# A change to a kernel

A Trainium2 kernel in Tile for eight cores. Each change is traced through the code before it is run; then its result is given, and at the end why.

## The inputs

From the reference program:

~~~python
kernel_name = 'mk_seq_preln_d1_jaxref_r8_a8cc95'
~~~

The reference program's inputs, by name, type and shape, before any split over the cores:

~~~text
L0_attn_x: bfloat16 [1, 2048, 256]
L0_attn_w_qkv: bfloat16 [384, 256]
L0_attn_w_proj: bfloat16 [256, 256]
L0_attn_q_gain: bfloat16 [16]
L0_ffn_w_router: bfloat16 [256, 8]
L0_ffn_w1: bfloat16 [8, 256, 176]
L0_ffn_w2: bfloat16 [8, 176, 256]
L0_ffn_w3: bfloat16 [8, 256, 176]
L0_ffn_ws1: bfloat16 [256, 352]
L0_ffn_ws2: bfloat16 [352, 256]
L0_ffn_ws3: bfloat16 [256, 352]
~~~

## The kernel

This version passes the check below. Parts that the changes do not touch are left out, as marked.

~~~python
import numpy as np
import ml_dtypes
import concourse.bass as bass
import concourse.tile as tile
from concourse import mybir
F32 = mybir.dt.float32
BF16 = mybir.dt.bfloat16
F16 = mybir.dt.float16
ACT = mybir.ActivationFunctionType
ALU = mybir.AluOpType
AX = mybir.AxisListType
T, D, H, KV, HD = 2048, 256, 16, 4, 16
E, F, FS = 8, 176, 352
HID = E * F + FS
NHT = 14
RMS_EPS = 1.1920929e-07
LN_EPS = 1e-5
SHIFT = 10.0
GMAX = 2.4
NEG = -30000.0
class Bank:
    def __init__(self, cls):
        self.cls, self.idx, self.left = cls, None, 0
class Direct:
    def __init__(self):
        self.turn = 0
    def op(self, eng, dur, fn, r=(), w=(), banks=(), pr=0.0, cols=0):
        for b in banks:
            if b.idx is None:
                b.idx = 3 + self.turn
                self.turn = (self.turn + 1) % 3
        fn()
class Sched:
    LAT = {"PE": 0, "DVE": 70, "ACT": 95, "POOL": 70}
    def __init__(self, nm, ns):
        self.ops, self.writer, self.readers = [], {}, {}
        self.free = {"m": list(range(nm)), "s": list(range(ns))}
        self.at, self.warm, self.first, self.guard = {}, None, 1e9, None
    def load(self, name, t):
        self.at[name] = t
    def op(self, eng, dur, fn, r=(), w=(), banks=(), pr=0.0, cols=0):
        o = dict(eng=eng, dur=dur, fn=fn, pr=(pr, len(self.ops)), deps={}, t0=0, banks=list(banks), cols=cols, end=None, attn=False, give=None)
        for x in r:
            if x in self.writer:
                o["deps"][self.writer[x]] = True
            if x in self.at:
                o["t0"] = max(o["t0"], self.at[x])
            self.readers.setdefault(x, []).append(len(self.ops))
        for x in list(w) + list(banks):
            if x in self.at:
                o["t0"] = max(o["t0"], self.at[x])
            raw = x in banks
            if x in self.writer:
                o["deps"].setdefault(self.writer[x], raw)
            for k in self.readers.get(x, ()):
                if k != len(self.ops):
                    o["deps"].setdefault(k, False)
            self.writer[x], self.readers[x] = len(self.ops), []
        for b in banks:
            b.left += 1
        self.ops.append(o)
    def run(self):
        now = {"PE": 0.0, "DVE": 0.0, "ACT": 0.0, "POOL": 0.0}
        todo = {e: [k for k, o in enumerate(self.ops) if o["eng"] == e] for e in now}
        order, ticks, release = [], {}, []
        t = 0.0
        while any(todo.values()):
            release.sort(key=lambda q: q[0])
            while release and release[0][0] <= t:
                _, b = release.pop(0)
                self.free[b.cls].append(b.idx)
            nxt = [q[0] for q in release]
            for e in now:
                if now[e] > t:
                    nxt.append(now[e])
                    continue
                best, soon = None, []
                for k in todo[e]:
                    o = self.ops[k]
                    if best is not None and self.ops[best]["pr"] <= o["pr"]:
                        continue
                    ready = o["t0"]
                    for d, raw in o["deps"].items():
                        p = self.ops[d]
                        if p["end"] is None:
                            ready = None
                            break
                        lat = (self.LAT[e] if raw else 0) if p["eng"] == e else 185
                        ready = max(ready, p["end"] + lat)
                    if ready is None:
                        continue
                    need = [b for b in o["banks"] if b.idx is None]
                    if need and not self.free[need[0].cls]:
                        rel = [q[0] for q in release if q[1].cls == need[0].cls]
                        if not rel:
                            continue
                        ready = max(ready, min(rel))
                    if ready > t:
                        nxt.append(ready)
                        soon.append((o["pr"], ready))
                        continue
# ... lines 102 to 118 left out
                for b in o["banks"]:
                    if b.idx is None:
                        b.idx = self.free[b.cls].pop(0)
                dur = o["dur"]
                if e == "PE":
                    tk = int(t // 3413)
                    dur = dur / (2.0 if ticks.get(tk - 1, 0) >= 3060 else 1.2)
                    ticks[tk] = ticks.get(tk, 0) + o["cols"]
                if o["attn"]:
                    self.first = min(self.first, t)
                o["end"] = now[e] = t + dur
                nxt.append(now[e])
                order.append((t, best))
                if o["give"]:
                    release.append((now[e] + 200, o["give"]))
                    nxt.append(now[e] + 200)
                for b in o["banks"]:
                    b.left -= 1
                    if b.left == 0:
                        release.append((now[e], b))
                        nxt.append(now[e])
            nxt = [q for q in nxt if q > t]
            assert nxt or not any(todo.values()), "scheduler stuck"
            if nxt:
                t = min(nxt)
        for _, k in sorted(order, key=lambda q: q[0]):
            if isinstance(k, tuple):
                k[0](k[1])
            else:
                if self.guard and self.ops[k]["attn"]:
                    self.guard()
                    self.guard = None
                self.ops[k]["fn"]()
        return max(o["end"] for o in self.ops)
def input_shard_spec():
    return {}
def _rope():
    inv = (np.float32(1.0) / np.float32(10000.0) ** (np.arange(0, HD, 2, dtype=np.float32) / np.float32(HD))).astype(np.float32)
    fr = np.outer(np.arange(T, dtype=np.float32), inv).astype(np.float32)
    c, s = np.cos(fr).astype(np.float32), np.sin(fr).astype(np.float32)
    return np.concatenate([c, c, s, -s], axis=1)
def kernel(tc, ins, outs):
    nc = tc.nc
# ... lines 162 to 181 left out
    blob = np.concatenate([qtab_np.reshape(8, 128, 64), ktab_np.reshape(8, 128, 64), np.ascontiguousarray(ma).view(np.float32).reshape(8, 128, 64)], axis=2)
# ... lines 183 to 189 left out
    ET = mybir.EngineType
    with ExitStack() as st:
        cst = st.enter_context(tc.tile_pool(name="cst", bufs=1))
        psp = st.enter_context(tc.tile_pool(name="psp", bufs=1, space=bass.MemoryType.PSUM))
        NS, NM = 2, 3
        ps = [psp.tile([128, 1024], F32, name=f"ps{i}") for i in range(NS)]
        pm = [psp.tile([128, 512], F32, name=f"pm{i}") for i in range(NM)]
        pm.append(psp.tile([128, 512], F32, name="pm3"))
        pm += [ps[1][:, 0:512], ps[1][:, 512:1024]]
        py = pm[3][:, 0:272].rearrange("p (h d) -> p h d", h=16)
        w_sb = cst.tile([128, 3, 256], BF16, name="w_sb")
        x_k = cst.tile([128, 2, 256], BF16, name="x_k")
        x_own = cst.tile([128, 2, 256], BF16, name="x_own")
        cids = cst.tile([128, 320], F16, name="cids")
        idh = cids[:, 0:128]
        idb = cids[:, 128:256].bitcast(BF16)
        mbs = cids[:, 256:320].rearrange("p (g j) -> p g j", g=4)
        idf = cst.tile([128, 128], F32, name="idf")
        blob = cst.tile([128, 192], F32, name="blob")
# ... lines 209 to 211 left out
        gq = cst.tile([128, 16], BF16, name="gq")
        wp_sb = cst.tile([128, 2, 256], BF16, name="wp_sb")
        wr_sb = cst.tile([128, 2, 8], BF16, name="wr_sb")
        sel_sb = cst.tile([9, NHT * 128], BF16, name="sel_sb")
        w1_sb = cst.tile([128, 2, NHT * 128], BF16, name="w1_sb")
        w3_sb = cst.tile([128, 2, NHT * 128], BF16, name="w3_sb")
        w2_sb = cst.tile([128, NHT, 256], BF16, name="w2_sb")
        wv = wqkv.rearrange("(t p) d -> p t d", p=128)
        xv = x.rearrange("(b p c) d -> c p b d", b=2, p=128, c=8)
        with tc.manual_schedule(engines={ET.SP}):
# ... lines 222 to 230 left out
        S = Sched(NM, NS)
# ... lines 232 to 234 left out
        def T(shape, dt=F32):
            uid[0] += 1
            return cst.tile(shape, dt, name=f"t{uid[0]}")
        def V(bank, shape, dt=F32):
            t = (ps if bank.cls == "s" else pm)[bank.idx]
            ap = t[:] if dt == F32 else t[:].bitcast(dt)
            n = 1
            for q in shape:
                n *= q
            ap = ap[:, 0:n]
            if len(shape) == 1:
                return ap
            names = "abcd"[:len(shape)]
            return ap.rearrange(f"p ({' '.join(names)}) -> p {' '.join(names)}", **dict(zip(names[1:], shape[1:])))
        def dve(n, fn, mode=1, **kw):
            S.op("DVE", 66 + n / (0.96 * mode), fn, **kw)
        def act(n, fn, psum=True, ptr=0, **kw):
            S.op("ACT", (50 if psum else 93) + 0.833 * n + 93 * ptr, fn, **kw)
        def pool(dur, fn, **kw):
            S.op("POOL", dur, fn, **kw)
        def pe(cols, fn, kpart=1.0, **kw):
            S.op("PE", sum(max(c, 30) for c in cols), fn, cols=sum(cols) * kpart, **kw)
        v, a, p, te = nc.vector, nc.scalar, nc.gpsimd, nc.tensor
        tt, ts, stt = v.tensor_tensor, v.tensor_scalar, v.scalar_tensor_tensor
        def table(name, w, **kw):
            S.op("ACT", 1283, lambda: a.preload_act_table_set(name), w=w, **kw)
        def rsqrt(o, n, name, pr, tab="tab6"):
            act(n, lambda: a.activation(out=o, in_=o, func=ACT.Ln), psum=False, r=[name, tab], w=[name], pr=pr)
            act(n, lambda: a.activation(out=o, in_=o, func=ACT.Exp, scale=-0.5), psum=False, r=[name, tab], w=[name], pr=pr)
        ones = T([128, 128], BF16)
        ks, vs, kts = T([128, 256], F16), T([128, 136], F16), T([128, 256], F16)
        scrap = T([1, 16], F16)
        kva, vva = T([128, 8, 256], F16), T([128, 8, 136], F16)
        qpad = [T([128, 4, 4, 32], F16) for _ in range(2)]
        QTb = [[T([128, 4, 128], F16) for _ in range(4)] for _ in range(2)]
# ... lines 270 to 272 left out
        WT = [T([128, 2, 128], BF16) for _ in range(3)]
# ... lines 274 to 282 left out
        ks4 = ks.rearrange("p (i h d) -> p i h d", i=2, h=4)
        vs4 = vs.rearrange("p (i h d) -> p i h d", i=2, h=4)
        for i, val in enumerate((1.0, 0.5, -0.5)):
            dve(1, lambda i=i, val=val: v.memset(c3[:, i:i + 1], val), w=["c3"], pr=-50)
        dve(128, lambda: v.memset(ks[:], 0.0), w=["ks"], pr=-50)
        dve(8, lambda: v.memset(ks4[:, :, :, 16:17], 1.0), w=["ks"], pr=-50)
        dve(8, lambda: v.memset(vs4[:, :, :, 16:17], 1.0), w=["vs"], pr=-50)
        for h in range(4):
            dve(256, lambda h=h: v.memset(QTb[0][h][:], 0.0), w=[f"QTb0{h}"], pr=-50)
        pool(450, lambda: p.memset(qpad[0][:], 0.0), w=["qpad0"], pr=-50)
        pool(450, lambda: p.memset(qpad[1][:], 0.0), w=["qpad1"], pr=-50)
        for b in range(2):
            pool(80, lambda b=b: p.memset(cb[b][:, 8:16], 0.5 if b == 0 else 1.0), w=[f"cb{b}"], pr=-49)
        class Ternary:
            def __init__(self, src, n, nm, tok, pr, diag_act=True, late=0):
                q2 = 2 * n
                sv = src.rearrange("p t (g k) -> p (t g) k", g=2)
                self.nm = nm
                sb, sf, s3 = T([128, q2], BF16), T([128, q2]), T([128, 3, q2])
                self.a, self.q, self.dg = T([128, q2, 128], BF16), T([128, q2, 128], BF16), T([128, q2, 128], BF16)
                dve(256 * n, lambda: v.tensor_reduce(out=sf[:], in_=sv, axis=AX.X, op=ALU.add, apply_absolute_value=True), r=[tok], w=[nm + "sf"], pr=pr)
                dve(4, lambda: ts(out=sb[:], in0=sf[:], scalar1=1.0 / 128, scalar2=1e-8, op0=ALU.mult, op1=ALU.max), r=[nm + "sf"], w=[nm + "sb"], pr=pr)
                dve(12, lambda: tt(out=s3[:], in0=sb[:, None, :].to_broadcast([128, 3, q2]), in1=c3[:, :, None].to_broadcast([128, 3, q2]), op=ALU.mult), r=[nm + "sb", "c3"], w=[nm + "s3"], pr=pr)
                for i in range(q2):
                    pi = pr + late * (i // 2)
                    S.op("DVE", 163, lambda i=i: ts(out=self.a[:, i, :], in0=sv[:, i, :], scalar1=s3[:, 1, i:i + 1], scalar2=None, op0=ALU.is_gt),
                         r=[tok, nm + "s3"], w=[f"{nm}a{i}"], pr=pi)
                    S.op("DVE", 163, lambda i=i: ts(out=self.q[:, i, :], in0=sv[:, i, :], scalar1=s3[:, 2, i:i + 1], scalar2=-1.0, op0=ALU.is_lt, op1=ALU.mult),
                         r=[tok, nm + "s3"], w=[f"{nm}q{i}"], pr=pi)
                    if diag_act:
                        S.op("ACT", 293, lambda i=i: a.mul(out=self.dg[:, i, :], in_=idb, mul=s3[:, 0, i:i + 1]), r=["cids", nm + "s3"], w=[f"{nm}d{i}"], pr=pi)
                    else:
                        pool(300, lambda i=i: p.tensor_scalar(out=self.dg[:, i, :], in0=idb, scalar1=s3[:, 0, i:i + 1], scalar2=None, op0=ALU.mult),
                             r=["cids", nm + "s3"], w=[f"{nm}d{i}"], pr=pi)
            def transpose(self, bank, u, pr):
                def f():
                    pt = V(bank, (2, 128))
                    for k in range(2):
                        te.matmul(out=pt[:, k, :], lhsT=self.a[:, 2 * u + k, :], rhs=self.dg[:, 2 * u + k, :], start=True, stop=False)
                        te.matmul(out=pt[:, k, :], lhsT=self.q[:, 2 * u + k, :], rhs=self.dg[:, 2 * u + k, :], start=False, stop=True)
                pe([128] * 4, f, r=[f"{self.nm}{x}{2 * u + k}" for x in "aqd" for k in range(2)], banks=[bank], pr=pr)
        def w_rows(tn, t, pr, u=0, cp="ACT"):
            bk = Bank("m")
            tn.transpose(bk, u, pr)
            if cp == "ACT":
                act(256, lambda: a.copy(out=WT[t][:], in_=V(bk, (2, 128))), banks=[bk], w=[f"WT{t}"], pr=pr)
            else:
                dve(256, lambda: v.tensor_copy(out=WT[t][:], in_=V(bk, (2, 128))), banks=[bk], w=[f"WT{t}"], pr=pr)
        def centred(src, tok, mv, dst, cols, nm, pr, cp, prc=None):
            bs, xc = T([128, 6]), T([128, 256], F16)
            dve(256, lambda: v.bn_stats(out=bs[:], in_=src), r=[tok], w=[nm + "bs"], pr=pr)
            dve(6, lambda: v.bn_aggr(out=mv, in_=bs[:]), r=[nm + "bs"], w=[nm + "mv"], pr=pr)
            S.op("DVE", 230, lambda: ts(out=xc[:], in0=src, scalar1=mv[:, 0:1], scalar2=None, op0=ALU.subtract), r=[tok, nm + "mv"], w=[nm + "xc"], pr=pr)
            bx = Bank("m")
            pe([128] * 2, lambda: [te.transpose(out=V(bx, (2, 128), F16)[:, k, :], in_=xc[:, 128 * k:128 * (k + 1)], identity=idh) for k in range(2)],
               r=[nm + "xc", "cids"], banks=[bx], pr=pr)
            f = lambda e_: (lambda: e_(out=dst[:, :, cols], in_=V(bx, (2, 128), F16)))
            if cp == "ACT":
                act(256, f(a.copy), banks=[bx], w=[nm + "xT"], pr=pr)
            else:
                dve(256, f(v.tensor_copy), mode=2, banks=[bx], w=[nm + "xT"], pr=pr)
        def rope_ops(eng, dst, src, tab, n, hh, nm, r, w, banks, pr, tabtok):
            ra, rb = T([128, n, hh, 16]), T([128, n, hh, 16])
            N = n * hh * 16
            cc = tab[:, :, None, 0:16].to_broadcast([128, n, hh, 16])
            s1 = tab[:, :, None, 16:24].to_broadcast([128, n, hh, 8])
            s2 = tab[:, :, None, 24:32].to_broadcast([128, n, hh, 8])
            E_ = {"DVE": v, "POOL": p}[eng]
            d = (lambda q: 66 + q / 0.96) if eng == "DVE" else (lambda q: 140 + 2.11 * q)
            S.op(eng, d(N), lambda: E_.tensor_tensor(out=ra[:], in0=src(), in1=cc, op=ALU.mult), r=r + [tabtok], w=[nm + "ra"], banks=banks, pr=pr)
            S.op(eng, d(N / 2), lambda: E_.tensor_tensor(out=rb[:, :, :, 0:8], in0=src()[:, :, :, 8:16], in1=s1, op=ALU.mult), r=r + [tabtok], w=[nm + "rb1"], banks=banks, pr=pr)
            S.op(eng, d(N / 2), lambda: E_.tensor_tensor(out=rb[:, :, :, 8:16], in0=src()[:, :, :, 0:8], in1=s2, op=ALU.mult), r=r + [tabtok], w=[nm + "rb2"], banks=banks, pr=pr)
            S.op(eng, d(N), lambda: E_.tensor_tensor(out=dst, in0=ra[:], in1=rb[:], op=ALU.add), r=[nm + "ra", nm + "rb1", nm + "rb2"], w=w, pr=pr)
        def kv_own(pr):
            nm = "k"
            mv, ev, ss = T([128, 2, 2]), T([128, 2]), T([128, 2, 5])
            for t in range(2):
                centred(x_k[:, t, :], "x_k", mv[:, t, :], xkT, slice(128 * t, 128 * t + 128), f"kb{t}", pr, ("ACT", "DVE")[t])
            bk = Bank("m")
            o = lambda: V(bk, (2, 128))
            def mm(t):
                for k in range(2):
                    te.matmul(out=o()[:, t, :], lhsT=xkT[:, k, 128 * t:128 * (t + 1)], rhs=WT[2][:, k, :], start=(t == k == 0), stop=(k == 1), skip_group_check=True)
            for t in range(2):
                pe([128] * 2, lambda t=t: mm(t), r=[f"kb{t}xT", "WT2"], banks=[bk], pr=pr)
            mvt = ["kb0mv", "kb1mv"]
            dve(2, lambda: ts(out=ev[:], in0=mv[:, :, 1], scalar1=LN_EPS, scalar2=RMS_EPS, op0=ALU.add, op1=ALU.mult), r=mvt, w=["kev"], pr=pr + 1)
            dve(2, lambda: ts(out=ss[:, :, 4], in0=mv[:, :, 1], scalar1=LN_EPS, scalar2=1.0 / 256, op0=ALU.add, op1=ALU.mult), r=mvt, w=["krs"], pr=pr + 1)
            sq, kr = T([128, 2, 64]), T([128, 2, 4, 16])
            act(128, lambda: a.activation(out=sq[:], in_=o()[:, :, 0:64], func=ACT.Square, scale=0.25), banks=[bk], w=["ksq"], pr=pr)
            rope_ops("DVE", kr[:], lambda: o()[:, :, 0:64].rearrange("p t (h d) -> p t h d", h=4), ktab, 2, 4, nm, [], ["kr"], [bk], pr, "blob")
            dve(128, lambda: v.tensor_reduce(out=ss[:, :, 0:4], in_=sq.rearrange("p t (h d) -> p t h d", h=4), axis=AX.X, op=ALU.add), r=["ksq"], w=["krs"], pr=pr)
            dve(8, lambda: tt(out=ss[:, :, 0:4], in0=ss[:, :, 0:4], in1=ev[:, :, None].to_broadcast([128, 2, 4]), op=ALU.add), r=["krs", "kev"], w=["krs"], pr=pr)
            rsqrt(ss[:], 10, "krs", pr)
            dve(128, lambda: tt(out=ks4[:, :, :, 0:16], in0=kr[:], in1=ss[:, :, 0:4, None].to_broadcast([128, 2, 4, 16]), op=ALU.mult), r=["kr", "krs"], w=["ks"], pr=pr)
            dve(128, lambda: tt(out=vs4[:, :, :, 0:16], in0=o()[:, :, 64:128].rearrange("p t (h d) -> p t h d", h=4),
                                in1=ss[:, :, 4:5, None].to_broadcast([128, 2, 4, 16]), op=ALU.mult), r=["krs"], banks=[bk], w=["vs"], pr=pr + 0.3)
            kt = Bank("m")
            pe([128] * 2, lambda: [te.transpose(out=V(kt, (2, 128), F16)[:, i, :], in_=ks[:, 128 * i:128 * (i + 1)], identity=idh) for i in range(2)],
               r=["ks", "cids"], banks=[kt], pr=pr)
            dve(256, lambda: v.tensor_copy(out=kts[:], in_=V(kt, (256,), F16)), mode=2, banks=[kt], w=["kts"], pr=pr)
            def share():
                with tc.collective(replica_groups=[list(range(8))], shared_outs=[kva[:], vva[:]], sems=2) as cc:
                    rk, rv_ = cc.sems
                    cc.remote_dma_broadcast_einops(kva[:], kts[:], remote_sem=rk, repeat="R p f -> S p R f")
                    cc.remote_dma_broadcast_einops(vva[:], vs[:], remote_sem=rv_, repeat="R p f -> S p R f")
                    cc.wait_inc(rk, 16, acquire=[kva[:]])
                    cc.wait_inc(rv_, 16, acquire=[vva[:]])
            def late_loads():
                nc.sync.dma_start(out=scrap[:], in_=kva[0:1, 0, 0:16])
                nc.sync.dma_start(out=wp_sb[:], in_=wproj.rearrange("(t p) d -> p t d", p=128))
                nc.sync.dma_start(out=wr_sb[:], in_=wr.rearrange("(k p) e -> p k e", p=128))
                nc.sync.dma_start(out=idf[:], in_=idf_d[:, :])
                nc.sync.dma_start(out=sel_sb[:], in_=sel_d[:, :])
                for wsb, we, wsh in ((w1_sb, w1, ws1), (w3_sb, w3, ws3)):
                    for k in range(2):
                        nc.sync.dma_start(out=wsb[:, k, 0:E * F].rearrange("p (e f) -> p e f", e=E),
                                          in_=we[:, 128 * k:128 * (k + 1), :].rearrange("e p f -> p e f"))
                    nc.sync.dma_start(out=wsb[:, :, E * F:HID], in_=wsh.rearrange("(k p) f -> p k f", p=128))
                nc.sync.dma_start(out=w2_sb[:, 0:11, :], in_=w2[:, :, :].flatten_outer_dims().rearrange("(t p) d -> p t d", p=128))
                nc.sync.dma_start(out=w2_sb[:, 11:13, :], in_=ws2[0:256, :].rearrange("(t p) d -> p t d", p=128))
                nc.sync.dma_start(out=w2_sb[0:96, 13, :], in_=ws2[256:352, :])
            def share_and_load():
                share()
                late_loads()
            pool(2500, share_and_load, r=["kts", "vs"], w=["kva"], pr=pr)
        qev, qmv = T([128, 2]), T([128, 2, 2])
        def q_stats(b, pr):
            centred(x_own[:, b, :], "x_own", qmv[:, b, :], xoT, slice(128 * b, 128 * b + 128), f"qb{b}", pr, ("ACT", "DVE")[b])
            dve(1, lambda: ts(out=qev[:, b:b + 1], in0=qmv[:, b, 1:2], scalar1=LN_EPS, scalar2=RMS_EPS, op0=ALU.add, op1=ALU.mult), r=[f"qb{b}mv"], w=[f"qev{b}"], pr=pr)
        def q_block(b, h0, h1, pr, early):
            nh = h1 - h0
            N = 64 * nh
            nm = f"q{b}{h0}"
            bk = Bank("m")
            def mm(u):
                t = h0 // 2 + u
                o = V(bk, (N,))[:, 128 * u:128 * (u + 1)]
                for k in range(2):
                    te.matmul(out=o, lhsT=xoT[:, k, 128 * b:128 * (b + 1)], rhs=WT[t][:, k, :], start=(u == k == 0), stop=(k == 1), skip_group_check=True)
            for u in range(N // 128):
                pe([128] * 2, lambda u=u: mm(u), r=[f"qb{b}xT", f"WT{h0 // 2 + u}"], banks=[bk], pr=pr)
            sq, ss, qr = T([128, N]), T([128, 4 * nh]), T([128, 1, 4 * nh, 16])
            act(N, lambda: a.activation(out=sq[:], in_=V(bk, (N,)), func=ACT.Square, scale=0.25), banks=[bk], w=[nm + "sq"], pr=pr)
            rope_ops("DVE", qr[:], lambda: V(bk, (1, 4 * nh, 16)), qtab[:, b:b + 1, :], 1, 4 * nh, nm, [], [nm + "qr"], [bk], pr, "blob")
            dve(N, lambda: v.tensor_reduce(out=ss[:], in_=sq.rearrange("p (h d) -> p h d", d=16), axis=AX.X, op=ALU.add), r=[nm + "sq"], w=[nm + "ss"], pr=pr)
            S.op("DVE", 80, lambda: ts(out=ss[:], in0=ss[:], scalar1=qev[:, b:b + 1], scalar2=None, op0=ALU.add), r=[nm + "ss", f"qev{b}"], w=[nm + "ss"], pr=pr)
            rsqrt(ss[:], 4 * nh, nm + "ss", pr)
            dve(4 * nh, lambda: tt(out=ss[:], in0=ss[:], in1=g4[:, 4 * h0:4 * h1], op=ALU.mult), r=[nm + "ss", "g4"], w=[nm + "ss"], pr=pr)
            dve(N, lambda: tt(out=qpad[b][:, :, h0:h1, 0:16].rearrange("p g h d -> p h g d"), in0=qr[:, 0].rearrange("p (h g) d -> p h g d", h=nh),
                              in1=ss.rearrange("p (h g) -> p h g", h=nh)[:, :, :, None].to_broadcast([128, nh, 4, 16]), op=ALU.mult),
                r=[nm + "qr", nm + "ss"], w=[f"qpad{b}"], pr=pr)
            qt = Bank("m")
            def tr():
                q_ = V(qt, (4, 128), F16)
                for g in range(4):
                    te.transpose(out=q_[:, g, :], in_=qpad[b][:, g, :, :].rearrange("p h d -> p (h d)"), identity=idh)
            pe([128] * 4, tr, r=[f"qpad{b}", "cids"], banks=[qt], pr=pr)
            for h in range(h0, h1):
                cp = lambda f, h=h: (lambda: f(out=QTb[b][h][32 * h:32 * h + 32], in_=V(qt, (4, 128), F16)[32 * h:32 * h + 32]))
                if early and h % 2 == 1:
                    act(512, cp(a.copy), banks=[qt], w=[f"QTb{b}{h}"], pr=pr)
                else:
                    dve(512, cp(v.tensor_copy), mode=2, banks=[qt], w=[f"QTb{b}{h}"], pr=pr)
        steps = [(0, t, hp) for hp in range(2) for t in range(4)] + [(0, t, None) for t in range(4, 8)]
        steps += [(1, t, hp) for t in range(12) for hp in range(2)] + [(1, t, None) for t in range(12, 16)]
        lastav = {0: [n for n, q in enumerate(steps) if q[0] == 0][-1], 1: len(steps) - 1}
        lastexp = [0]
        def attn_step(n):
            b, t, hp = steps[n]
            i = t - 8 * b
            lo = 16 * i if i >= 0 else 0
            w_ = 128 - lo
            bk = Bank("s")
            pt, ptok = (pdiag[i], f"pd{i}") if i >= 0 else (pfull[t % 3], f"pf{t % 3}")
            heads = range(4) if hp is None else range(2 * hp, 2 * hp + 2)
            f0 = 64 if hp is None else 0
            nh = len(heads)
            def sc():
                sp = V(bk, (nh, 4, 128 - f0))
                for h2, h in enumerate(heads):
                    te.matmul(out=sp[:, h2, :, lo - f0:], lhsT=kva[:, t // 2, 128 * (t % 2):128 * (t % 2) + 128], rhs=QTb[b][h][:, :, lo:128], start=True, stop=i < 0, skip_group_check=True)
                    if i >= 0:
                        te.matmul(out=sp[:, h2, :, lo - f0:lo - f0 + 16], lhsT=mas[:], rhs=mbs, start=False, stop=True, skip_group_check=True)
            pe([4 * w_] * nh + ([64] * nh if i >= 0 else []), sc, r=["kva", "shf0", "shf1", "rv"] + [f"QTb{b}{h}" for h in heads] + ["blob", "cids"], banks=[bk], pr=n)
            S.ops[-1]["attn"] = True
            ph = f"{ptok}h"
            hh0, hh1 = 4 * heads[0], 4 * heads[-1] + 4
            act(4 * nh * w_, lambda: a.activation(out=pt[:, hh0:hh1, lo:128], in_=V(bk, (4 * nh, 128 - f0))[:, :, lo - f0:], func=ACT.Exp),
                r=[ptok], w=[f"{ph}{h}" for h in heads], banks=[bk], pr=n)
            lastexp[0] = len(S.ops) - 1
            first = n == (0 if b == 0 else lastav[0] + 1)
            def av():
                for q, hh in enumerate(range(hh0, hh1)):
                    te.matmul(out=py[:, hh, :], lhsT=pt[:, hh, :], rhs=vva[:, t // 2, 68 * (t % 2) + 17 * (hh // 4):68 * (t % 2) + 17 * (hh // 4) + 17], start=(first and q == 0), stop=(t == 8 * b + 7), skip_group_check=True)
            pe([17] * (4 * nh), av, r=[f"{ph}{h}" for h in heads] + ["kva"], w=["py"], pr=n + 1.6)
            S.ops[-1]["attn"] = True
        def post(b, pr, dp, tail):
            nm = f"p{b}"
            P = lambda k: pr + dp * k
            mb_ = lambda: Bank("m")
            rden, yn, ssy, yT = T([128, 16]), T([128, 16, 16], F16), T([128, 1]), T([128, 2, 128], F16)
            S.op("DVE", 165, lambda: v.reciprocal(out=rden[:], in_=py[:, :, 16]), r=["py"], w=[nm + "rden"], pr=P(0))
            dve(256, lambda: tt(out=yn[:], in0=py[:, :, 0:16], in1=rden[:, :, None].to_broadcast([128, 16, 16]), op=ALU.mult), r=["py", nm + "rden"], w=[nm + "yn"], pr=P(0))
            if tail:
                S.ops[-1]["give"] = Bank("m")
                S.ops[-1]["give"].idx = 3
            junk = T([128, 256])
            yf = yn.rearrange("p h d -> p (h d)")
            if tail:
                act(256, lambda: a.activation(out=junk[:], in_=yf, func=ACT.Square, scale=1.0 / 16, accum_out=ssy[:]), psum=False, ptr=1, r=[nm + "yn"], w=[nm + "ssy"], pr=P(0))
            else:
                dve(320, lambda: stt(out=junk[:], in0=yf, scalar=1.0 / 256, in1=yf, op0=ALU.mult, op1=ALU.mult, accum_out=ssy[:]), r=[nm + "yn"], w=[nm + "ssy"], pr=P(0))
# ... lines 496 to 547 left out
                def cm(s0, s1, g=g, b7=b7):
                    cp = V(b7, (4, 128))
                    for s_ in range(s0, s1):
                        m = 4 * g + s_
                        te.matmul(out=cp[:, s_, :], lhsT=sel_sb[:, 128 * m:128 * (m + 1)], rhs=cT[:], start=True, stop=True)
# ... lines 553 to 564 left out
            for m2, n in enumerate(widths):
                W = n
                m0 = sum(widths[:m2])
                b8 = Bank("s" if n == 4 else "m")
                def ab_(s_, m0=m0, n=n, b8=b8):
                    ab = V(b8, (2, n, 128))
                    m = m0 + s_
                    for q, wsb in enumerate((w1_sb, w3_sb)):
                        for k in range(2):
                            te.matmul(out=ab[:, q, s_, :], lhsT=wsb[:, k, 128 * m:128 * m + 128], rhs=hT[:, k, :], start=(k == 0), stop=(k == 1))
# ... lines 575 to 578 left out
                N = 128 * n
# ... lines 580 to 594 left out
                def y2m(m0=m0, n=n):
                    for m in range(m0, m0 + n):
                        te.matmul(out=V(y2, (256,)), lhsT=hb[:, m, :], rhs=w2_sb[:, m, :], start=(m == 0), stop=(m == NHT - 1))
                pe([256] * n, y2m, r=[f"{nm}hb{m2}", "wm", "wpad"], banks=[y2], pr=prm + 0.05 if tail else P(12) + 0.1 * m2)
            dve(256, lambda: tt(out=o_sb[b][:], in0=V(y2, (256,)), in1=x1[:, b, :], op=ALU.add), r=[nm + "x1"], banks=[y2], w=[f"o{b}"], pr=P(13))
        def warm(i):
            te.matmul(out=ps[i][:, 0:128], lhsT=ones[:], rhs=ones[:], start=True, stop=True, skip_group_check=True)
        S.warm = warm
        def true_max():
            nonlocal S, WT, qpad, QTb, xoT, qev, qmv
            kept = S, WT, qpad, QTb, xoT, qev, qmv
            with tc.If(rv[0] != 0, preferred_fallthrough_block=False):
                S = Direct()
                WT = [T([128, 2, 128], BF16) for _ in range(2)]
# ... lines 609 to 626 left out
                for b in range(2):
# ... lines 628 to 631 left out
                    with tc.For_i(0, 16) as hh:
                        for ch in range(b + 1):
                            for r2 in range(2):
                                o = ps[0][:, 512 * r2:512 * r2 + 512]
                                rs = 4 * ch + 2 * r2
                                te.matmul(out=o.rearrange("p (r k) -> p r k", r=2), lhsT=QTa[b][:, bass.ds(hh, 1), :].rearrange("p o k -> p (o k)"), rhs=kva[:, rs:rs + 2, :], start=True, stop=ch != b)
                                if ch == b:
                                    te.matmul(out=o, lhsT=idh, rhs=mask[:, 512 * r2:512 * r2 + 512], start=False, stop=True)
                            v.tensor_reduce(out=rd[:, ch:ch + 1], in_=ps[0][:], axis=AX.X, op=ALU.max)
                        v.tensor_reduce(out=rm[:, bass.ds(hh, 1)], in_=rd[:, 0:b + 1], axis=AX.X, op=ALU.max)
                    ts(out=shf[:], in0=rm[:], scalar1=-1.0, scalar2=SHIFT, op0=ALU.mult, op1=ALU.add)
                    for q_ in (qpad[b], kept[2][b]):
                        v.tensor_copy(out=q_[:, :, :, 16].rearrange("p g h -> p h g"), in_=shf.rearrange("p (h g) -> p h g", h=4))
                    for g in range(4):
                        te.transpose(out=V(py_, (4, 128), F16)[:, g, :], in_=qpad[b][:, g, :, :].rearrange("p h d -> p (h d)"), identity=idh)
                    for h in range(4):
                        v.tensor_copy(out=kept[3][b][h][32 * h:32 * h + 32], in_=V(py_, (4, 128), F16)[32 * h:32 * h + 32])
            S, WT, qpad, QTb, xoT, qev, qmv = kept
        py_ = Bank("m")
        py_.idx = 3
        every = [cst.tile([128, 8, 256], BF16, name=f"every{b}") for b in range(2)]
        def gather(b):
            with tc.collective(replica_groups=[list(range(8))], shared_outs=[every[b][:]], sems=1) as cc:
                (recv,) = cc.sems
                cc.remote_dma_broadcast_einops(every[b][:], o_sb[b][:], remote_sem=recv, repeat="R p f -> S p R f")
                cc.wait_inc(recv, 16, acquire=[every[b][:]])
            nc.sync.dma_start(out=out[0].rearrange("(b p c) d -> p b (c d)", b=2, p=128, c=8)[:, b, :], in_=every[b].rearrange("p c f -> p (c f)"))
        tk = Ternary(w_sb[:, 2:3, :], 1, "tk", "w_k", -40)
        w_rows(tk, 2, -40, cp="DVE")
        tq = Ternary(w_sb[:, 0:2, :], 2, "tq", "w_q", -30, late=18)
        pool(150, lambda: p.tensor_scalar(out=g4[:], in0=gq[:], scalar1=0.25, scalar2=None, op0=ALU.mult), r=["gq"], w=["g4"], pr=-40)
        act(16, lambda: a.activation(out=gab[:], in_=gq[:], func=ACT.Abs, scale=4.0), psum=False, r=["gq"], w=["gab"], pr=-25)
        pool(150, lambda: p.tensor_scalar(out=gsh[:], in0=gab[:], scalar1=-1.0, scalar2=SHIFT, op0=ALU.mult, op1=ALU.add), r=["gab"], w=["gsh"], pr=-40)
        for b in range(2):
            pool(150, lambda b=b: p.tensor_copy(out=qpad[b][:, :, :, 16].rearrange("p g h -> p h g"), in_=gsh.rearrange("p (h g) -> p h g", h=4)),
                 r=["gsh"], w=[f"qpad{b}", f"shf{b}"], pr=-40)
        kv_own(-36)
        gmx, flg, rv = T([128, 1]), T([128, 1], mybir.dt.int32), []
        dve(16, lambda: v.tensor_reduce(out=gmx[:], in_=gq[:], axis=AX.X, op=ALU.max, apply_absolute_value=True), r=["gq"], w=["gmx"], pr=-45)
        dve(1, lambda: ts(out=flg[:], in0=gmx[:], scalar1=GMAX, scalar2=None, op0=ALU.is_gt), r=["gmx"], w=["flg"], pr=-45)
        dve(300, lambda: rv.append(nc.values_load(flg[0:1, 0:1], engines=[ET.PE, ET.Activation, ET.DVE, ET.Pool, ET.SP], min_val=0, max_val=1)), r=["flg"], w=["rv"], pr=-45)
        for i in range(1, 8):
            for u in range(2):
                pool(20 + 108 * i, lambda i=i, u=u: p.memset(pdiag[i][:, 8 * u:8 * u + 8, 0:16 * i], 0.0), r=[] if i < 4 else ["kva"], w=[f"pd{i}"], pr=-20 + i * 2)
        for h in range(4):
            pool(430, lambda h=h: p.memset(QTb[1][h][:], 0.0), r=["kva"], w=[f"QTb1{h}"], pr=2)
        pool(300, lambda: (p.memset(w1_sb[:, :, HID:], 0.0), p.memset(w3_sb[:, :, HID:], 0.0), p.memset(w2_sb[96:128, 13, :], 0.0)), r=["kva"], w=["wpad"], pr=12)
        w_rows(tq, 0, -30)
        for b in range(2):
            q_stats(b, (-26, 4)[b])
        q_block(0, 0, 2, -28, True)
        w_rows(tq, 1, -12, u=1)
        q_block(0, 2, 4, -10, True)
        q_block(1, 0, 4, 4.5, False)
        wpt = Ternary(wp_sb[:], 2, "tp", "wp", 11, diag_act=False)
        for u in range(2):
            bw = Bank("m")
            wpt.transpose(bw, u, 11)
            dve(256, lambda u=u, bw=bw: v.tensor_copy(out=WpT[:, :, 128 * u:128 * (u + 1)], in_=V(bw, (2, 128))), banks=[bw], w=["WpT"], pr=11)
        bwr = Bank("m")
        pe([32] * 2, lambda: [te.matmul(out=V(bwr, (8,)), lhsT=ones[:], rhs=wr_sb[:, k, :], start=(k == 0), stop=(k == 1)) for k in range(2)], r=["ones", "wr"], banks=[bwr], pr=12)
        for k in range(2):
            dve(8, lambda k=k: stt(out=wrc[:, k, :], in0=V(bwr, (8,)), scalar=-1.0 / 256, in1=wr_sb[:, k, :], op0=ALU.mult, op1=ALU.add), r=["wr"], banks=[bwr], w=["wrc"], pr=12)
        for n in range(lastav[0] + 1):
            attn_step(n)
        post(0, 14, 1.7, False)
        pool(300, lambda: gather(0), r=["o0"], w=["g0"], pr=40)
        for n in range(lastav[0] + 1, len(steps)):
# ... lines 700 to 703 left out
        S.guard = true_max
        with tc.manual_schedule(engines={ET.PE, ET.Activation, ET.DVE, ET.Pool, ET.SP}):
# ... lines 706 to 708 left out
~~~

## The check

Each version is built for the chip and then run in the instruction-level simulator with its race detector on. The run must end, and the outputs must be finite and agree with the reference within bounds. A version can fail by a data race, a semaphore race, a deadlock, NaN or inf, wrong values, a read of memory that it has not written, or a refusal by the build. The simulator fills memory that was never written with NaN and refuses most reads of bytes that still belong to an earlier tile. Tile gives a tile its slot at its first write; tiles of one tag take their slots in the order in which the code first writes them, while other ready work may be reordered; a deadlock over slots is found when the kernel is built.

## Change 1, to the kernel above

~~~diff
--- before.py
+++ after.py
@@ -62,7 +62,7 @@
     def run(self):
         now = {"PE": 0.0, "DVE": 0.0, "ACT": 0.0, "POOL": 0.0}
         todo = {e: [k for k, o in enumerate(self.ops) if o["eng"] == e] for e in now}
-        order, ticks, release = [], {}, []
+        order, ticks, release, held = [], {}, [], False
         t = 0.0
         while any(todo.values()):
             release.sort(key=lambda q: q[0])
@@ -70,6 +70,12 @@
                 _, b = release.pop(0)
                 self.free[b.cls].append(b.idx)
             nxt = [q[0] for q in release]
+            g = self.ops[self.guard_after]["end"]
+            if self.guard and not held and g is not None and t >= g - 1700:
+                held = True
+                order.append((t, (self.guard, None)))
+                for e in ("PE", "DVE", "ACT"):
+                    now[e] = max(now[e], t) + 750
             for e in now:
                 if now[e] > t:
                     nxt.append(now[e])
@@ -143,11 +149,8 @@
                 t = min(nxt)
         for _, k in sorted(order, key=lambda q: q[0]):
             if isinstance(k, tuple):
-                k[0](k[1])
+                k[0](*([] if k[1] is None else [k[1]]))
             else:
-                if self.guard and self.ops[k]["attn"]:
-                    self.guard()
-                    self.guard = None
                 self.ops[k]["fn"]()
         return max(o["end"] for o in self.ops)
 def input_shard_spec():
@@ -294,20 +297,28 @@
         for b in range(2):
             pool(80, lambda b=b: p.memset(cb[b][:, 8:16], 0.5 if b == 0 else 1.0), w=[f"cb{b}"], pr=-49)
         class Ternary:
-            def __init__(self, src, n, nm, tok, pr, diag_act=True, late=0):
+            def __init__(self, src, n, nm, tok, pr, diag_act=True, late=0, split=False):
                 q2 = 2 * n
                 sv = src.rearrange("p t (g k) -> p (t g) k", g=2)
                 self.nm = nm
                 sb, sf, s3 = T([128, q2], BF16), T([128, q2]), T([128, 3, q2])
                 self.a, self.q, self.dg = T([128, q2, 128], BF16), T([128, q2, 128], BF16), T([128, q2, 128], BF16)
-                dve(256 * n, lambda: v.tensor_reduce(out=sf[:], in_=sv, axis=AX.X, op=ALU.add, apply_absolute_value=True), r=[tok], w=[nm + "sf"], pr=pr)
+                if split:
+                    junk = T([128, 128], BF16)
+                    for i in range(q2):
+                        act(128, lambda i=i: a.activation(out=junk[:], in_=sv[:, i, :], func=ACT.Abs, accum_out=sf[:, i:i + 1]), psum=False, ptr=1, r=[tok], w=[nm + "sf"], pr=pr)
+                else:
+                    dve(256 * n, lambda: v.tensor_reduce(out=sf[:], in_=sv, axis=AX.X, op=ALU.add, apply_absolute_value=True), r=[tok], w=[nm + "sf"], pr=pr)
                 dve(4, lambda: ts(out=sb[:], in0=sf[:], scalar1=1.0 / 128, scalar2=1e-8, op0=ALU.mult, op1=ALU.max), r=[nm + "sf"], w=[nm + "sb"], pr=pr)
                 dve(12, lambda: tt(out=s3[:], in0=sb[:, None, :].to_broadcast([128, 3, q2]), in1=c3[:, :, None].to_broadcast([128, 3, q2]), op=ALU.mult), r=[nm + "sb", "c3"], w=[nm + "s3"], pr=pr)
                 for i in range(q2):
                     pi = pr + late * (i // 2)
-                    S.op("DVE", 163, lambda i=i: ts(out=self.a[:, i, :], in0=sv[:, i, :], scalar1=s3[:, 1, i:i + 1], scalar2=None, op0=ALU.is_gt),
+                    on_pool = split and i >= 2
+                    E_ = p.tensor_scalar if on_pool else ts
+                    eng, ed = ("POOL", 574) if on_pool else ("DVE", 163)
+                    S.op(eng, ed, lambda i=i, E_=E_: E_(out=self.a[:, i, :], in0=sv[:, i, :], scalar1=s3[:, 1, i:i + 1], scalar2=None, op0=ALU.is_gt),
                          r=[tok, nm + "s3"], w=[f"{nm}a{i}"], pr=pi)
-                    S.op("DVE", 163, lambda i=i: ts(out=self.q[:, i, :], in0=sv[:, i, :], scalar1=s3[:, 2, i:i + 1], scalar2=-1.0, op0=ALU.is_lt, op1=ALU.mult),
+                    S.op(eng, ed, lambda i=i, E_=E_: E_(out=self.q[:, i, :], in0=sv[:, i, :], scalar1=s3[:, 2, i:i + 1], scalar2=-1.0, op0=ALU.is_lt, op1=ALU.mult),
                          r=[tok, nm + "s3"], w=[f"{nm}q{i}"], pr=pi)
                     if diag_act:
                         S.op("ACT", 293, lambda i=i: a.mul(out=self.dg[:, i, :], in_=idb, mul=s3[:, 0, i:i + 1]), r=["cids", nm + "s3"], w=[f"{nm}d{i}"], pr=pi)
@@ -358,6 +369,7 @@
             mv, ev, ss = T([128, 2, 2]), T([128, 2]), T([128, 2, 5])
             for t in range(2):
                 centred(x_k[:, t, :], "x_k", mv[:, t, :], xkT, slice(128 * t, 128 * t + 128), f"kb{t}", pr, ("ACT", "DVE")[t])
+            dve(300, lambda: rv.append(nc.values_load(flg[0:1, 0:1], engines=[ET.PE, ET.Activation, ET.DVE, ET.Pool, ET.SP], min_val=0, max_val=1)), r=["flg", "WT2", "kb1xT"], w=["rv"], pr=-45)
             bk = Bank("m")
             o = lambda: V(bk, (2, 128))
             def mm(t):
@@ -375,8 +387,8 @@
             dve(8, lambda: tt(out=ss[:, :, 0:4], in0=ss[:, :, 0:4], in1=ev[:, :, None].to_broadcast([128, 2, 4]), op=ALU.add), r=["krs", "kev"], w=["krs"], pr=pr)
             rsqrt(ss[:], 10, "krs", pr)
             dve(128, lambda: tt(out=ks4[:, :, :, 0:16], in0=kr[:], in1=ss[:, :, 0:4, None].to_broadcast([128, 2, 4, 16]), op=ALU.mult), r=["kr", "krs"], w=["ks"], pr=pr)
-            dve(128, lambda: tt(out=vs4[:, :, :, 0:16], in0=o()[:, :, 64:128].rearrange("p t (h d) -> p t h d", h=4),
-                                in1=ss[:, :, 4:5, None].to_broadcast([128, 2, 4, 16]), op=ALU.mult), r=["krs"], banks=[bk], w=["vs"], pr=pr + 0.3)
+            for t in range(2):
+                act(64, lambda t=t: a.mul(out=vs4[:, t, :, 0:16], in_=o()[:, t, 64:128].rearrange("p (h d) -> p h d", h=4), mul=ss[:, t, 4:5]), ptr=1, r=["krs"], banks=[bk], w=["vs"], pr=pr + 0.3)
             kt = Bank("m")
             pe([128] * 2, lambda: [te.transpose(out=V(kt, (2, 128), F16)[:, i, :], in_=ks[:, 128 * i:128 * (i + 1)], identity=idh) for i in range(2)],
                r=["ks", "cids"], banks=[kt], pr=pr)
@@ -405,7 +417,8 @@
             def share_and_load():
                 share()
                 late_loads()
-            pool(2500, share_and_load, r=["kts", "vs"], w=["kva"], pr=pr)
+            pool(2500, share_and_load, r=["kts", "vs", "rv", "shf0", "shf1"], w=["kva"], pr=pr)
+            S.guard_after = len(S.ops) - 1
         qev, qmv = T([128, 2]), T([128, 2, 2])
         def q_stats(b, pr):
             centred(x_own[:, b, :], "x_own", qmv[:, b, :], xoT, slice(128 * b, 128 * b + 128), f"qb{b}", pr, ("ACT", "DVE")[b])
@@ -432,18 +445,19 @@
             dve(N, lambda: tt(out=qpad[b][:, :, h0:h1, 0:16].rearrange("p g h d -> p h g d"), in0=qr[:, 0].rearrange("p (h g) d -> p h g d", h=nh),
                               in1=ss.rearrange("p (h g) -> p h g", h=nh)[:, :, :, None].to_broadcast([128, nh, 4, 16]), op=ALU.mult),
                 r=[nm + "qr", nm + "ss"], w=[f"qpad{b}"], pr=pr)
-            qt = Bank("m")
-            def tr():
-                q_ = V(qt, (4, 128), F16)
-                for g in range(4):
-                    te.transpose(out=q_[:, g, :], in_=qpad[b][:, g, :, :].rearrange("p h d -> p (h d)"), identity=idh)
-            pe([128] * 4, tr, r=[f"qpad{b}", "cids"], banks=[qt], pr=pr)
-            for h in range(h0, h1):
-                cp = lambda f, h=h: (lambda: f(out=QTb[b][h][32 * h:32 * h + 32], in_=V(qt, (4, 128), F16)[32 * h:32 * h + 32]))
-                if early and h % 2 == 1:
-                    act(512, cp(a.copy), banks=[qt], w=[f"QTb{b}{h}"], pr=pr)
-                else:
-                    dve(512, cp(v.tensor_copy), mode=2, banks=[qt], w=[f"QTb{b}{h}"], pr=pr)
+            for part in ((range(h0, h1, 2), range(h0 + 1, h1, 2)) if early else (range(h0, h1),)):
+                qt = Bank("m")
+                def tr(qt=qt):
+                    q_ = V(qt, (4, 128), F16)
+                    for g in range(4):
+                        te.transpose(out=q_[:, g, :], in_=qpad[b][:, g, :, :].rearrange("p h d -> p (h d)"), identity=idh)
+                pe([128] * 4, tr, r=[f"qpad{b}", "cids"], banks=[qt], pr=pr)
+                for h in part:
+                    cp = lambda f, h=h, qt=qt: (lambda: f(out=QTb[b][h][32 * h:32 * h + 32], in_=V(qt, (4, 128), F16)[32 * h:32 * h + 32]))
+                    if early and h % 2 == 1:
+                        act(512, cp(a.copy), banks=[qt], w=[f"QTb{b}{h}"], pr=pr)
+                    else:
+                        dve(512, cp(v.tensor_copy), mode=2, banks=[qt], w=[f"QTb{b}{h}"], pr=pr)
         steps = [(0, t, hp) for hp in range(2) for t in range(4)] + [(0, t, None) for t in range(4, 8)]
         steps += [(1, t, hp) for t in range(12) for hp in range(2)] + [(1, t, None) for t in range(12, 16)]
         lastav = {0: [n for n, q in enumerate(steps) if q[0] == 0][-1], 1: len(steps) - 1}
@@ -464,7 +478,7 @@
                     te.matmul(out=sp[:, h2, :, lo - f0:], lhsT=kva[:, t // 2, 128 * (t % 2):128 * (t % 2) + 128], rhs=QTb[b][h][:, :, lo:128], start=True, stop=i < 0, skip_group_check=True)
                     if i >= 0:
                         te.matmul(out=sp[:, h2, :, lo - f0:lo - f0 + 16], lhsT=mas[:], rhs=mbs, start=False, stop=True, skip_group_check=True)
-            pe([4 * w_] * nh + ([64] * nh if i >= 0 else []), sc, r=["kva", "shf0", "shf1", "rv"] + [f"QTb{b}{h}" for h in heads] + ["blob", "cids"], banks=[bk], pr=n)
+            pe([4 * w_] * nh + ([64] * nh if i >= 0 else []), sc, r=["kva"] + [f"QTb{b}{h}" for h in heads] + ["blob", "cids"], banks=[bk], pr=n)
             S.ops[-1]["attn"] = True
             ph = f"{ptok}h"
             hh0, hh1 = 4 * heads[0], 4 * heads[-1] + 4
@@ -658,7 +672,7 @@
             nc.sync.dma_start(out=out[0].rearrange("(b p c) d -> p b (c d)", b=2, p=128, c=8)[:, b, :], in_=every[b].rearrange("p c f -> p (c f)"))
         tk = Ternary(w_sb[:, 2:3, :], 1, "tk", "w_k", -40)
         w_rows(tk, 2, -40, cp="DVE")
-        tq = Ternary(w_sb[:, 0:2, :], 2, "tq", "w_q", -30, late=18)
+        tq = Ternary(w_sb[:, 0:2, :], 2, "tq", "w_q", -31, late=18, split=True)
         pool(150, lambda: p.tensor_scalar(out=g4[:], in0=gq[:], scalar1=0.25, scalar2=None, op0=ALU.mult), r=["gq"], w=["g4"], pr=-40)
         act(16, lambda: a.activation(out=gab[:], in_=gq[:], func=ACT.Abs, scale=4.0), psum=False, r=["gq"], w=["gab"], pr=-25)
         pool(150, lambda: p.tensor_scalar(out=gsh[:], in0=gab[:], scalar1=-1.0, scalar2=SHIFT, op0=ALU.mult, op1=ALU.add), r=["gab"], w=["gsh"], pr=-40)
@@ -669,7 +683,6 @@
         gmx, flg, rv = T([128, 1]), T([128, 1], mybir.dt.int32), []
         dve(16, lambda: v.tensor_reduce(out=gmx[:], in_=gq[:], axis=AX.X, op=ALU.max, apply_absolute_value=True), r=["gq"], w=["gmx"], pr=-45)
         dve(1, lambda: ts(out=flg[:], in0=gmx[:], scalar1=GMAX, scalar2=None, op0=ALU.is_gt), r=["gmx"], w=["flg"], pr=-45)
-        dve(300, lambda: rv.append(nc.values_load(flg[0:1, 0:1], engines=[ET.PE, ET.Activation, ET.DVE, ET.Pool, ET.SP], min_val=0, max_val=1)), r=["flg"], w=["rv"], pr=-45)
         for i in range(1, 8):
             for u in range(2):
                 pool(20 + 108 * i, lambda i=i, u=u: p.memset(pdiag[i][:, 8 * u:8 * u + 8, 0:16 * i], 0.0), r=[] if i < 4 else ["kva"], w=[f"pd{i}"], pr=-20 + i * 2)
~~~

### Trace

1. The diff, hunk by hunk.
 - `Sched.run`, head: adds `held`. The guard enters `order` once `t >= g - 1700`, where `g` is the end of op `guard_after`. PE, DVE and ACT are pushed 750 later.
 - `run`, tail: a tuple with `None` is called with no argument, and the old emission of the guard before the first `attn` op goes.
 - `Ternary`: with `split`, four ACT `Abs` activations with `accum_out=sf[:, i:i+1]` replace one DVE reduce. For `i >= 2`, the compares go to Pool.
 - `kv_own`: the `values_load` of `flg` is added, with `r=["flg", "WT2", "kb1xT"]`, `w=["rv"]`.
 - `kv_own`: the V scaling becomes two ACT `mul` ops.
 - The share op reads also `rv`, `shf0`, `shf1`, and `S.guard_after` is set.
 - `q_block`: when `early`, there are two banks `qt`, each with four transposes, one for even heads and one for odd heads.
 - `attn_step`: the score matmul drops the tokens `shf0`, `shf1`, `rv`.
 - `tq`: priority -31 and `split=True`.
 - The old `values_load` after the `flg` compare is removed.

2. Guard placement. `g` is `None` until the share op is picked, at which time its end is start + 2500. The guard is then placed at the first event with t at least start + 800. Even if no event falls in between, `now["POOL"]` is in `nxt`, so t = end is visited. The guard test stands ahead of the engine loop, so at equal t the stable sort keeps the guard first. Does an attention matmul get ahead of it? Score matmuls read "kva" and need the share op's end plus 185 on PE, so no. `self.guard` is set by `S.guard = true_max`, and it is no longer cleared, but `held` limits it to one placement.

3. Banks in the guard. `true_max` uses `ps[0]`, `pm[3]` through `py_`, and `Direct` takes indices 3 to 5, which are `pm[3]` and the halves of `ps[1]`. Attention scores and `py` come later than the guard, so no live partial sum of theirs is overwritten. Could block-0 ops emitted after the guard undo its shift? The guard copies `shf` into `kept[2][b]`, the scheduled `qpad[b]`, column 16. `q_block` writes columns 0:16 only. A later transpose therefore carries the shift. Parts of `true_max` are left out and nothing is concluded about them.

4. `split`. For `tq`, n = 2 and q2 = 4. i = 0 writes `sf[:, 0:1]`, i = 3 writes `sf[:, 3:4]`, all four under "tqsf", chained by writer edges. The `sb` op reads "tqsf", whose writer is the last of the chain. `sv[:, i, :]` is [128, 128], matching `junk`. The Trainium skill, ScalarE page, gives ACTIVATE an accumulator output over the free dimension. Pool compares at i = 2, 3 take SBUF operands only, so the PSUM ban for GpSimd is not touched. The late bound `E_=E_` is captured. Those tokens are read by `transpose` with u = 1 under the same names `tqa2`, `tqq3`.

5. V scaling. `o()[:, t, 64:128]` is [128, 64] in PSUM, viewed (4, 16), and the output `vs4[:, t, :, 0:16]` is the same shape in SBUF F16. `ss[:, t, 4:5]` is a [128, 1] scale. ScalarE may read PSUM. Both ops hold `bk` and read "krs" after `rsqrt`. Columns 16 keep their ones. This matches the old multiplication.

6. `q_block`, early, h0 = 0, h1 = 2: parts are (0) and (1). Each takes its own "m" bank, `qt=qt` bound in `tr` and in `cp`. Each copy reads its 32 partitions. The banks are released by `left` after one copy each. With h0 = 2 the heads are 2 and 3. Nothing is misindexed.

7. The moved read of `flg`. The added line is `dve(300, lambda: rv.append(nc.values_load(flg[0:1, 0:1], ...)), r=["flg", "WT2", "kb1xT"], w=["rv"], pr=-45)` inside `kv_own`. Python names first: are `flg` and `rv` bound when used? They are closure variables of `kernel`, assigned after `kv_own(-36)` returns, and the lambda runs only when the schedule is emitted. No NameError.

8. Who writes "flg" under that name, and when is that writer registered? The call order is `kv_own(-36)`, then `gmx, flg, rv = T([128, 1]), ...`, then the reduce with `w=["gmx"]`, then `ts(out=flg[:], ...)` with `w=["flg"]`. `Sched.op` builds edges at registration: `if x in self.writer: o["deps"][self.writer[x]] = True`. When the load is registered, "flg" has no entry in `writer`, so the load gets no edge from it. It does append itself to `readers["flg"]`.

9. The compare is then registered with `w=["flg"]`. The loop `for k in self.readers.get(x, ()): ... o["deps"].setdefault(k, False)` adds an edge from the compare to the load, as write after read. `run` cannot pick the compare while the load's `end` is `None`. Both are DVE ops at priority -45. So the load starts after WT2 and kb1xT, ends 366 or more later, and only then does the compare run. Every legal order has the load first, whatever the durations.

10. Does anything else write `flg` earlier? `flg` is a fresh tile from `T([128, 1], mybir.dt.int32)`, and its only printed writer is the compare. Being created after the omitted loads' section, it is not filled by a DMA there. Does emission restore the order? Ops are emitted by `sorted(order, key=lambda q: q[0])`, that is by start time, so `values_load` is traced before the write. An engine-semaphore tracker that follows program order sees a read with no prior writer and orders the compare behind it.

11. Is there a cycle in the schedule? The load depends on WT2 and kb1xT; the compare depends on the load and on "gmx". The share op waits for "rv". No loop closes, so the scheduler does not stick. The removed block at the end took away the one correctly registered load; nothing replaces it.

12. Consequence. `flg[0:1, 0:1]` is read by five engines into registers while its bytes were never written. The branch `rv[0] != 0` rests on that fill, and with `max_val=1` the value is outside the range. The read of unwritten memory comes ahead of any later effect on the branch or the outputs. A refusal at build of a read with no slot is the nearest alternative, since Tile gives the slot at the first write.

13. Weighing. Steps 2 to 6 close. Steps 8 to 10 show a read before the first write on every schedule. The forecast is a failure by a read of memory never written, met before any wrong value could reach an output.

Verdict before the run: it reads memory that it has not written, or goes out of bounds (chance of passing: 4 in 100).

### Result

The version read memory that it had not written, or went out of bounds.

~~~text
concourse.bass_interp.WorkerFailure: Worker process crashed during simulation: 1 (exit code 1), 2 (exit code 1), 3 (exit code 1), 4 (exit code 1), 5 (exit code 1), 6 (exit code 1), 7 (exit code 1), 8 (exit code 1)
Worker 1 raised RuntimeError: Attempt to read data for sbuf tensor t72_206 (id: 92) accessed memory that's uninitialized
(The other workers' errors are in this exception's `raised`, and on stderr.)
~~~

## Trying a fix

Steps 8 to 10 hold: the "flg" load is registered before its writer. The unwritten tensor t72_206 (id 92), read in worker 1, is likely `flg`; left-out lines hide the tile count. The reduce and compare must be registered before `kv_own(-36)`; the load stays where the change put it.

~~~diff
--- before.py
+++ after.py
@@ -680,8 +680,8 @@
             pool(150, lambda b=b: p.tensor_copy(out=qpad[b][:, :, :, 16].rearrange("p g h -> p h g"), in_=gsh.rearrange("p (h g) -> p h g", h=4)),
                  r=["gsh"], w=[f"qpad{b}", f"shf{b}"], pr=-40)
-        kv_own(-36)
         gmx, flg, rv = T([128, 1]), T([128, 1], mybir.dt.int32), []
         dve(16, lambda: v.tensor_reduce(out=gmx[:], in_=gq[:], axis=AX.X, op=ALU.max, apply_absolute_value=True), r=["gq"], w=["gmx"], pr=-45)
         dve(1, lambda: ts(out=flg[:], in0=gmx[:], scalar1=GMAX, scalar2=None, op0=ALU.is_gt), r=["gmx"], w=["flg"], pr=-45)
+        kv_own(-36)
         for i in range(1, 8):
             for u in range(2):
~~~

The load now takes a true edge from the compare, which takes one from the reduce, so the flag is written before five engines read it. No tile, bank or semaphore is added and no cycle arises. The remaining risk is the earlier guard: left-out lines of `true_max` may use tiles whose Pool compares start later, and the altered order may shift that. The failing version was built, which does not settle this risk. Chance of passing: 85 in 100.

The patched version passed the check.

The run confirms that registering the reduce and the compare before `kv_own(-36)` removes the uninitialized read. That makes `flg` the tensor in question, which the try called likely because the tile count rests on left-out lines. It was not run on a chip. The patch cures the fault, adds only the needed edge and gives up no part of the change. The guard placement and the other hunks were not tested alone, so none is proven.

## Why change 1 failed

The rule comes from the code of `Sched.op`: an op gets a read-after-write edge only if the token's writer is already registered (`if x in self.writer`). Before the change the load stood after the registration of the compare, which protected it.

On a chip the failing program would load the branch value before the compare writes it, so `tc.If(rv[0] != 0, ...)` would rest on leftover bytes: harm is possible when they disagree with the true flag (not run).

The trace in hindsight. Steps 8 to 10 hold and decided the case. Step 12's alternative, a refusal at build for a read without a slot, is settled by the result: the program was built and failed in simulation.

Step 3 argues from a transpose that comes later than the guard. It leaves open a transpose that starts before the guard while its copy into `QTb` starts after it, and parts of `true_max` are left out. The patched version keeps the guard, split, V scaling and bank hunks, so the closings of steps 2 to 6 agree with a passing run, which does not prove any of them alone.

To carry over. When an op is moved into a helper under a scheduler that builds edges at registration, check that, for each token it reads and another op must write first, that writer is registered before the moved op is, either earlier in the helper or before its call. It is not enough that the Python name is bound when the lambda runs.
